# A change to a kernel

A Trainium2 kernel in raw Bass. Each change is traced through the code before it is run; then its result is given, and at the end why.

## The inputs

From the reference program:

~~~python
kernel_name = 'mk_xattn_ffn_d1_seqx_r8_7290b5'
~~~

The reference program's inputs, by name, type and shape:

~~~text
x: float32 [64, 64, 128]
ctx_1024: float32 [64, 64, 128]
L0_xattn_ln_g: float32 [128]
L0_xattn_ln_b: float32 [128]
L0_xattn_cln_g: float32 [128]
L0_xattn_cln_b: float32 [128]
L0_xattn_Wq: float32 [128, 1024]
L0_xattn_Wkv: float32 [128, 128]
L0_xattn_Wo: float32 [1024, 128]
L0_xattn_Wff1: float32 [128, 1024]
L0_xattn_Wff2: float32 [512, 128]
L0_ffn_ln1_g: float32 [128]
L0_ffn_ln1_b: float32 [128]
L0_ffn_ln2_g: float32 [128]
L0_ffn_ln2_b: float32 [128]
L0_ffn_wq: float32 [128, 128]
L0_ffn_bq: float32 [128]
L0_ffn_wk: float32 [128, 128]
L0_ffn_bk: float32 [128]
L0_ffn_wv: float32 [128, 128]
L0_ffn_bv: float32 [128]
L0_ffn_wo: float32 [128, 128]
L0_ffn_bo: float32 [128]
L0_ffn_gate_w: float32 [128, 8]
L0_ffn_gate_b: float32 [8]
L0_ffn_w1: float32 [8, 128, 512]
L0_ffn_b1: float32 [8, 512]
L0_ffn_w2: float32 [8, 512, 128]
L0_ffn_b2: float32 [8, 128]
~~~

## The kernel

This version passes the check below. Parts that the changes do not touch are left out, as marked.

~~~python
from contextlib import ExitStack
import concourse.bass as bass
from concourse import mybir
from concourse.alu_op_type import AluOpType as ALU
F32 = mybir.dt.float32
F32R = mybir.dt.float32r
I32 = mybir.dt.int32
ACT = mybir.ActivationFunctionType
AX_X = mybir.AxisListType.X
P = 128
SEQ = 64
PER_TILE = P // SEQ
TILES = 4
GT = TILES * P
GB = GT // SEQ
HEADS = 16
HP = HEADS // 2
D1 = 64
D2 = P // HEADS
QH = 4
QW = QH * D2
FF = 512
FC = FF // P
EXPERTS = 8
BLOCK = 128
BA = BLOCK // P
WIDE = 128
PAIRS = 3
EPS = 1e-5
SCALE1 = float(D1) ** -0.5
SCALE2 = float(D2) ** -0.5
LN_G, LN_B, CLN_G, CLN_B, LN1_G, LN1_B, LN2_G, LN2_B, BQ, BK = range(10)
EW1, EW2, EB1, EB2, EN = 0, FF, FF + FC * P, FF + FC * P + FC, FF + FC * P + FC + P
RN, RT, RI, ROW = 0, P, 2 * P, 2 * P + 1
RANKS_AT = 5
SLOTS = 6
def psum_uses(attn1, attn2, prepare):
    uses = []
# ... lines 39 to 43 left out
            uses += ["X0"]
        uses += [f"Q{h}" for h in range(HP)]
    if attn2:
        uses += ["H"]
    for p in range(TILES):
        if attn2 and p == 0:
            uses += ["k2", "q2", "v2a", "v2b"]
        if attn1:
            uses += [f"fg{p}", f"fh{p}"]
        if attn1 and p:
            uses += [f"o1a{p - 1}", f"o1b{p - 1}"]
        if attn2 and p:
            uses += [f"o2{p - 1}"]
    if attn1:
        uses += [f"o1a{TILES - 1}", f"o1b{TILES - 1}"]
    if attn2:
        uses += [f"o2{TILES - 1}", "O", "P"]
    if prepare:
        uses += ["X"]
    if attn2:
        uses += ["G"]
    if prepare:
        uses += ["C"]
    return [(name, at % 2) for at, name in enumerate(uses)]
MIDDLE_VECTOR_STEPS = 44
class Step:
    def __init__(self, g, attn1, attn2, prepare, route, before):
        self.g, self.attn1, self.attn2, self.prepare, self.route = g, attn1, attn2, prepare, route
        self.uses = psum_uses(attn1, attn2, prepare)
        self.used = [before(0), before(1)]
    def bank(self, name):
        return dict(self.uses)[name]
    def full(self, name):
        bank = self.bank(name)
        return self.used[bank] + [n for n, b in self.uses if b == bank].index(name) + 1
    def item1(self, p):
        return TILES * self.g + p
    def item2(self, p):
        return TILES * (self.g - 1) + p
def wait(engine, semaphore, value):
    if isinstance(value, int) and value <= 0:
        return
    engine.wait_ge(semaphore, value)
def build(nc, x, ctx_in, wq1, wk1, wv1, wo1, wff1, wff2, wq2, wk2, wv2, wo2, vectors, bv, bo, gate_w,
# ... lines 88 to 94 left out
    sorted_in = nc.dram_tensor("sorted_in", [idle_at + BLOCK, ROW], F32, kind="Internal").ap()
    es = ExitStack()
    with es:
        def sb(name, shape, dt=F32):
            return es.enter_context(nc.sbuf_tensor(name, shape, dt))
        def ps(name, shape):
            return es.enter_context(nc.psum_tensor(name, shape, F32))
        def sem(name):
            return es.enter_context(nc.semaphore(name))
        wq1_hi, wq1_lo = sb("wq1_hi", [P, HEADS * D1], F32R), sb("wq1_lo", [P, HEADS * D1], F32R)
        wff1_hi, wff1_lo = sb("wff1_hi", [P, 2 * FF], F32R), sb("wff1_lo", [P, 2 * FF], F32R)
        wk1_s = sb("wk1_s", [P, 2, D1])
        wv1_s = sb("wv1_s", [P, D1])
        wo1_s = sb("wo1_s", [P, HP, P])
        wff2_s = sb("wff2_s", [P, FC, P])
        wq2_s = sb("wq2_s", [P, P])
        wk2_s = sb("wk2_s", [P, P])
        wv2_s = sb("wv2_s", [P, P])
        wo2_s = sb("wo2_s", [P, P])
        vec = sb("vec", [P, 10])
        bv_s = sb("bv_s", [P, P])
        bo_s = sb("bo_s", [P, P])
        gw_s = sb("gw_s", [P, WIDE])
        gb_s = sb("gb_s", [P, EXPERTS])
# ... lines 119 to 151 left out
        pT2 = sb("pT2", [P, HP, P])
        yT = sb("yT", [P, GT])
        x1 = sb("x1", [P, TILES, P])
        z = sb("z", [P, TILES, P])
        hn = sb("hn", [P, TILES, P])
        hnT = sb("hnT", [P, GT])
        q2X = sb("q2X", [P, 2, TILES, P])
        k2X = sb("k2X", [P, 2, TILES, SEQ])
        v2block = sb("v2block", [P, GB, HP + PAIRS - 1, 2, D2 + 1])
        stage = sb("stage", [P, 2, 2 * HEADS * SEQ])
        kspread = stage[:, 0, 0:4 * QH * SEQ].rearrange("p (a s h j) -> p a s h j", a=2, s=2, h=QH)
        wq1_s, wff1_s = (stage[:, 0, i * 2 * FF:(i + 1) * 2 * FF] for i in range(2))
        o2 = sb("o2", [P, TILES, P])
        o2T = k2X[:].rearrange("p s t j -> p (s t j)")
        h2T = hnT
        max1 = sb("max1", [P, 2, HEADS])
        max2 = sb("max2", [P, 2, HEADS])
        sum1 = sb("sum1", [P, HEADS])
        inv1 = sb("inv1", [P, 2, HEADS])
        inv2 = sb("inv2", [P, 2, HEADS])
        rows_out = sb("rows_out", [P, TILES, ROW])
        logits = sb("logits", [P, TILES, EXPERTS])
        chosen_wide = sb("chosen_wide", [P, WIDE])
        chosen = chosen_wide[:, 0:TILES * EXPERTS].rearrange("p (t e) -> p t e", t=TILES)
        lmax = sb("lmax", [P, TILES])
        rank_count = sb("rank_count", [P, 2, TILES, EXPERTS])
# ... lines 178 to 199 left out
        def from_buffer(buffer, at, shape):
            names = "abcd"[:len(buffer.shape) - 1]
            flat = buffer[:].rearrange(f"p {' '.join(names)} -> p ({' '.join(names)})")
            if len(shape) == 1:
                return flat[:, at:at + shape[0]]
            return flat[:, at:at + shape[0] * shape[1]].rearrange("p (a b) -> p a b", a=shape[0])
# ... lines 206 to 213 left out
        shared = [ps(f"shared{i}", [P, GT]) for i in range(2)]
# ... lines 215 to 217 left out
        weights_in = sem("weights_in")
# ... lines 219 to 237 left out
        bank_full = [sem(f"bank_full{i}") for i in range(2)]
        bank_free = [sem(f"bank_free{i}") for i in range(2)]
# ... lines 240 to 251 left out
        spread_ready = sem("spread_ready")
# ... lines 253 to 274 left out
        FIRST = dict(attn1=True, attn2=False, prepare=True, route=False)
        SECOND = dict(attn1=True, attn2=True, prepare=True, route=False)
        MID = dict(attn1=True, attn2=True, prepare=True, route=True)
        LAST = dict(attn1=True, attn2=True, prepare=False, route=True)
        DRAIN = dict(attn1=False, attn2=True, prepare=False, route=True)
        ROUTE = dict(attn1=False, attn2=False, prepare=False, route=True)
        def in_bank(kind, b):
            return sum(bank == b for _, bank in psum_uses(kind["attn1"], kind["attn2"], kind["prepare"]))
        def first_step():
            return Step(0, before=lambda b: b, **FIRST)
        def second_step():
            return Step(1, before=lambda b: b + in_bank(FIRST, b), **SECOND)
        def at_middle(g, b):
            return b + in_bank(FIRST, b) + in_bank(SECOND, b) + (g - 2) * in_bank(MID, b)
        def middle_step(g):
            return Step(g, before=lambda b: at_middle(g, b), **MID)
        def last_step():
            return Step(groups - 1, before=lambda b: at_middle(groups - 1, b), **LAST)
        def drain_step():
            return Step(groups, before=lambda b: at_middle(groups - 1, b) + in_bank(LAST, b), **DRAIN)
        def route_step():
            return Step(groups + 1, before=lambda b: at_middle(groups - 1, b) + in_bank(LAST, b)
                        + in_bank(DRAIN, b), **ROUTE)
        def wait_read(engine, s, name):
            engine.wait_ge(bank_free[s.bank(name)], s.full(name))
        def group_rows(rows, g):
            return rows[:, bass.ds(g * TILES, TILES), :] if not isinstance(g, int) else \
                rows[:, g * TILES:(g + 1) * TILES, :]
        def run_pipeline(engine, body):
            body(first_step())
            body(second_step())
            with engine.Fori(2, groups - 1) as g:
                body(middle_step(g))
            body(last_step())
            body(drain_step())
            body(route_step())
        def buffers(s, which, p):
            own = int(which) - 1
            if not (s.attn1 and s.attn2) and p % 2:
                own = 1 - own
            return ((score1, prob1), (score2, prob2))[own]
        def transposes_before(s):
            if isinstance(s.g, int) and s.g == 0:
                return 0
            return TILES + (s.g - 1) * 2 * TILES
# ... lines 320 to 330 left out
        def tr_index(s, which, p):
            return transposes_before(s) + tr_order[(s.attn1, s.attn2)].index((which, p))
        def mid_bank(slot, c):
            at = c // 2 * GT + c % 2 * BLOCK
            return (score1, score2)[slot][:].rearrange("p h j -> p (h j)")[:, at:at + BLOCK]
        def turned_bank(slot):
            return transposed[:].rearrange("p h c -> p (h c)")[:, slot % 2 * GT:slot % 2 * GT + BLOCK]
        def y_bank(slot):
            return shared[slot % 2][:, 0:BLOCK]
        block = es.enter_context(nc.Block())
        WEIGHTS_IN = 16 * 18
        CONTEXT_IN = 16 * 4
        def for_blocks(engine, run):
            for s in range(SLOTS):
                run(s, s, 1)
            with engine.Fori(1, blocks // SLOTS) as i:
                for slot in range(SLOTS):
                    run(SLOTS * i + slot, slot, i + 1)
            for s in range(blocks // SLOTS * SLOTS, blocks):
                run(s, s % SLOTS, s // SLOTS + 1)
        def put_filling(engine, some):
            engine.wait_ge(filling_at_ready, 1)
            for e in some:
                at = engine.value_load(filling_at[0:1, e:e + 1], min_val=0, max_val=idle_at - BLOCK)
                engine.dma_start(sorted_in[bass.ds(at, BLOCK), :].rearrange("(p a) d -> p a d", p=P),
                                 filling[:]).then_inc(filled, 16)
        @block.sync
        def _(sp):
            xv = x.rearrange("(t p) d -> p t d", p=P)
            cv = ctx_in.rearrange("(t p) d -> p t d", p=P)
            sp.dma_start(x_s[:, 0:TILES, :], xv[:, 0:TILES, :]).then_inc(rows0_in, 16)
            sp.dma_start(c_s[:, 0:TILES, :], cv[:, 0:TILES, :]).then_inc(rows0_in, 16)
            sp.dma_start(vec[:], vectors).then_inc(context_in, 16)
            for half in range(2):
                sp.dma_start(wk1_s[:, half, :], wk1).then_inc(context_in, 16)
            sp.dma_start(wv1_s[:], wv1).then_inc(context_in, 16)
            sp.dma_start(wq1_s, wq1).then_inc(queries_in, 16)
            sp.dma_start(wff1_s, wff1).then_inc(queries_in, 16)
            sp.dma_start(wff2_s[:], wff2.rearrange("(c p) n -> p c n", p=P)).then_inc(weights_in, 16)
            sp.dma_start(wo1_s[:], wo1.rearrange("(c p) n -> p c n", p=P)).then_inc(weights_in, 16)
            for to, of in ((wq2_s, wq2), (wk2_s, wk2), (wv2_s, wv2), (wo2_s, wo2)):
                sp.dma_start(to[:], of).then_inc(weights_in, 16)
            for t in range(2):
                for b in range(PER_TILE):
                    for half in range(2):
                        rows, at = (PER_TILE * t + b) * QW, (2 * t + half) * QW
                        sp.dma_start(bias_qk[rows:rows + QW, half, :], vectors[at:at + QW, BQ:BK + 1]).then_inc(
                            weights_in, 16)
            sp.wait_ge(const_ready, 1)
            sp.dma_start(gw_s[:, 0:EXPERTS], gate_w).then_inc(weights_in, 16)
            for to, of in ((bv_s, bv), (bo_s, bo), (gb_s, gate_b)):
                sp.dma_start(to[:], of.partition_broadcast(P)).then_inc(weights_in, 16)
            sp.dma_start(x_s[:, TILES:, :], xv[:, TILES:, :]).then_inc(rows_in, 16)
            sp.dma_start(c_s[:, TILES:, :], cv[:, TILES:, :]).then_inc(rows_in, 16)
            sp.dma_start(sorted_in[idle_at:idle_at + BLOCK, :].rearrange("(p a) d -> p a d", p=P), filling[:]).then_inc(
                filled, 16)
            sp.dma_start(expert_all[:, apart:, :], experts[apart:].rearrange("e p n -> p e n")).then_inc(experts_in, 16)
            sp.wait_ge(next_rows, 2 * groups)
            sp.dma_start(expert_all[:, 0:apart, :], experts[0:apart].rearrange("e p n -> p e n")).then_inc(
                experts_in, 16)
            def load_block(s, slot, nth):
                wait(sp, y_ready, s - SLOTS + 1)
                at = sp.value_load(block_at_i[0:1, bass.ds(s, 1)], min_val=0, max_val=idle_at)
                if isinstance(s, int) and s == 0:
                    sp.wait_ge(scattered, 16 * tiles)
                    sp.wait_ge(filled, 16 * (1 + EXPERTS))
                sp.dma_start(block_rows[slot], sorted_in[bass.ds(at, BLOCK), :].rearrange(
                    "(p a) d -> p a d", p=P)).then_inc(block_in[slot], 16)
            put_filling(sp, range(0, EXPERTS, 2))
            sp.wait_ge(blocks_ready, 1)
            for_blocks(sp, load_block)
            for slot in range(SLOTS):
                sp.wait_ge(out_stored[slot], 16 * BA * len(range(slot, blocks, SLOTS)))
        @block.gpsimd
        def _(pool):
            steps = [0]
            def step(ins):
                steps[0] += 1
                ins.then_inc(const_step, 1)
                pool.wait_ge(const_step, steps[0])
            def inverse_root(which, n, ready, count, done):
                pool.wait_ge(ready, count)
                nc.gpsimd.tensor_tensor(rstd[which][:, 0:n], var[which][:, 0:n], minus_half[:, 0:n],
                                        ALU.pow).then_inc(done, 1)
            nc.gpsimd.memset(minus_half[:], -0.5).then_inc(half_ready, 1)
            nc.gpsimd.memset(ident[:], 0.0)
# ... lines 417 to 421 left out
            pool.wait_ge(half_ready, 1)
            inverse_root("next", 2 * TILES, next_var_ready, 1, next_rstd_ready)
            nc.gpsimd.memset(filling[:], 0.0)
            nc.gpsimd.memset(chosen_wide[:], 0.0)
            nc.gpsimd.memset(gw_s[:], 0.0)
            step(nc.gpsimd.memset(below[:], 1.0))
            for c in range(2):
                step(nc.gpsimd.memset(v2block[c * SEQ:(c + 1) * SEQ, :, 0:HP, c, D2:D2 + 1], 1.0))
            step(nc.gpsimd.affine_select(out=ident[:], in_=ident[:], compare_op=ALU.not_equal, fill=1.0,
                                         base=0, pattern=[[-1, P]], channel_multiplier=1))
            step(nc.gpsimd.affine_select(out=head_mask[:], in_=head_mask[:], compare_op=ALU.is_ge, fill=0.0,
                                         base=0, pattern=[[-D2, HEADS]], channel_multiplier=1))
            step(nc.gpsimd.affine_select(out=head_mask[:], in_=head_mask[:], compare_op=ALU.is_ge, fill=0.0,
                                         base=D2 - 1, pattern=[[D2, HEADS]], channel_multiplier=-1))
# ... lines 436 to 448 left out
            def spread(s, p):
                nc.gpsimd.tensor_tensor(
                    kspread[:, p % 2], k2X[:, :, None, p, :].to_broadcast([P, 2, QH, SEQ]),
                    own_head[:, None, :, None].to_broadcast([P, 2, QH, SEQ]), ALU.mult).then_inc(spread_ready, 1)
            def normalise(s, p):
                prob = buffers(s, "1", p)[1]
                pool.wait_ge(inv1_ready, s.item1(p) + 1)
                nc.gpsimd.tensor_tensor(prob[:], prob[:], inv1[:, p % 2, :, None].to_broadcast([P, HEADS, SEQ]),
                                        ALU.mult).then_inc(prob1_ready, 1)
            inverse_root("next", TILES, next_var_ready, 2, next_rstd_ready)
            def scatter(s):
                for t in range(TILES):
                    nc.gpsimd.indirect_dma_start(
                        out=sorted_in, out_offset=bass.IndirectOffsetOnAxis(ap=position_i[:, t:t + 1], axis=0),
                        in_=rows_out[:, t, :], in_offset=None).then_inc(scattered, 16)
            def body(s):
                if not (s.attn1 or s.attn2):
# ... lines 466 to 495 left out
            def block_out(s, slot, nth):
                pool.wait_ge(block_in[slot], 16 * nth)
                pool.wait_ge(expert_w_ready, s + 1)
                wait(pool, y_ready, s)
                rest = block_rows[slot][:, :, RT:RT + P]
                nc.gpsimd.tensor_tensor(rest, rest, expert_w[slot][:, None, EB2:EB2 + P].to_broadcast([P, BA, P]),
                                        ALU.add).then_inc(rest_ready, 1)
                if not (isinstance(s, int) and s == 0):
                    store(s - 1, (slot - 1) % SLOTS)
            def store(s, slot):
                for a in range(BA):
                    nc.gpsimd.indirect_dma_start(
                        out=out, out_offset=bass.IndirectOffsetOnAxis(ap=token_i[:, slot, a:a + 1], axis=0),
                        in_=y_rows[slot][:, a, :], in_offset=None, bounds_check=tokens - 1,
                        oob_is_err=False).then_inc(out_stored[slot], 16)
# ... lines 511 to 514 left out
        def _(act):
            def take(s, name):
                act.wait_ge(bank_full[s.bank(name)], s.full(name))
                return shared[s.bank(name)]
            def affine(to, bank, gain, bias):
                return nc.scalar.activation(to[:], bank[:], ACT.Identity, bias=vec[:, bias:bias + 1],
                                            scale=vec[:, gain:gain + 1])
            def free(s, name, ins):
                ins.then_inc(bank_free[s.bank(name)], 1)
            def copy_out(which, to, s, p):
                act.wait_ge(tr_full, tr_index(s, which, p) + 1)
                nc.scalar.copy(to[:, 0:HP // 2, :], transposed[:, 0:HP // 2, :])
                nc.scalar.copy(to[:, HP // 2:, :], transposed[:, HP // 2:, :]).then_inc(tr_free, 1)
            def out1(s, p):
                for b in range(PER_TILE):
                    bank = take(s, f"o1{'ab'[b]}{p}")
                    at = p * P + b * SEQ
                    free(s, f"o1{'ab'[b]}{p}",
                         nc.scalar.copy(oT[:, :, at:at + SEQ], bank[:].rearrange("p (h i) -> p h i", h=HP)))
            def normed(src, dst, at):
                for t in range(TILES):
                    last = nc.scalar.activation(dst[:, t, :], src[:, t, :], ACT.Identity,
                                                bias=shift_n["next"][:, at + t:at + t + 1],
                                                scale=rstd["next"][:, at + t:at + t + 1])
                return last
            def next_once(g):
                act.wait_ge(next_shift_ready, 2 * g + 1)
                normed(group_rows(x_s, g), xh, 0).then_inc(x_once, 1)
            def next_context(g):
                normed(group_rows(c_s, g), ch, TILES).then_inc(next_rows, 1)
            def next_twice(g):
                act.wait_ge(next_shift_ready, 2 * g + 2)
                normed(xh, xh, 0).then_inc(next_rows, 1)
# ... lines 548 to 554 left out
            def tanh(s, p):
                if p:
                    wait_read(act, s, f"fh{p - 1}")
                bank = take(s, f"fg{p}")
                nc.scalar.activation(tanh_g[:], bank[:], ACT.Tanh, scale=0.5).then_inc(tanh_done, 1)
            def route_in(s):
                act.wait_ge(ranks_full, s.g - 1)
                nc.scalar.copy(rank_count[:].rearrange("p w t e -> p w (t e)"), side_router[:, 0:2 * WIDE].rearrange(
                    "p (w n) -> p w n", w=2)[:, :, 0:TILES * EXPERTS]).then_inc(ranks_read, 1)
            def body(s):
# ... lines 565 to 633 left out
                if s.attn2:
                    copy_out("2", pT2, s, TILES - 1)
                if s.attn1:
                    out1(s, TILES - 1)
                if s.prepare:
                    next_twice(s.g + 1)
                if s.attn2:
                    free(s, "O", nc.scalar.copy(o2T[:], take(s, "O")[:]))
                if s.attn1:
                    act.wait_ge(y1_full, s.g + 1)
                    nc.scalar.copy(yT[:], side_y).then_inc(y1_read, 1)
                if s.prepare:
                    free(s, "X", affine(xnT, take(s, "X"), LN_G, LN_B))
                if s.attn2:
# ... lines 648 to 652 left out
            def expert_weights(s, slot):
                wait(act, y_ready, s - SLOTS + 1)
                e = act.value_load(block_expert_i[0:1, bass.ds(s, 1)], min_val=0, max_val=EXPERTS - 1)
                nc.scalar.copy(expert_w[slot], expert_all[:, bass.ds(e, 1), :].rearrange("p e n -> p (e n)")).then_inc(
                    expert_w_ready, 1)
            def turned_in(s, slot):
                act.wait_ge(block_turned, s + 1)
                nc.scalar.activation(blockT[slot % 2], turned_bank(slot), ACT.Identity,
                                     bias=vec[:, LN2_B:LN2_B + 1], scale=vec[:, LN2_G:LN2_G + 1]).then_inc(block_T, 1)
            def block_ahead(s, slot, nth):
                if not (isinstance(s, int) and s >= blocks - 1):
                    turned_in(s + 1, (slot + 1) % SLOTS)
                if not (isinstance(s, int) and s >= blocks - 2):
                    expert_weights(s + 2, (slot + 2) % SLOTS)
# ... lines 667 to 673 left out
        def _(dve):
            count = {"base": 0, "n": 0}
            def step(ins):
                count["n"] += 1
                ins.then_inc(dve_done, 1)
                dve.wait_ge(dve_done, count["base"] + count["n"])
            def statistics(which, tiles_of_rows, ready, count):
                for t, rows in enumerate(tiles_of_rows):
                    last = nc.vector.bn_stats(stat[which][:, t, :], rows)
                step(last)
                nc.vector.memset(carrier[:], 0.0)
                for t in range(len(tiles_of_rows)):
                    last = nc.vector.bn_aggr(mv[which][:, t, :], stat[which][:, t, :])
                step(last)
                n = len(tiles_of_rows)
                nc.vector.tensor_scalar(var[which][:, 0:n], mv[which][:, 0:n, 1], EPS, None, ALU.add).then_inc(ready, 1)
                dve.wait_ge(ready, count)
            def tiles_in(rows):
                return [rows[:, t, :] for t in range(TILES)]
            def norm(src, dst, count):
                statistics("rows", tiles_in(src), var_ready, count)
                return normed(src, dst, count)
            def normed(src, dst, count):
                dve.wait_ge(rstd_ready, count)
                for t in range(TILES):
                    last = nc.vector.tensor_scalar(dst[:, t, :], src[:, t, :], mv["rows"][:, t, 0:1],
                                                   rstd["rows"][:, t:t + 1], ALU.subtract, ALU.mult)
                return last
            def next_shift(n, count):
                dve.wait_ge(next_rstd_ready, count)
                nc.vector.scalar_tensor_tensor(out=shift_n["next"][:, 0:n], in0=mv["next"][:, 0:n, 0], scalar=-1.0,
                                               in1=rstd["next"][:, 0:n], op0=ALU.mult,
                                               op1=ALU.mult).then_inc(next_shift_ready, 1)
                dve.wait_ge(next_shift_ready, count)
            def next_first(g):
                wait(dve, next_rows, 2 * g)
                statistics("next", tiles_in(group_rows(x_s, g)) + tiles_in(group_rows(c_s, g)), next_var_ready,
                           2 * g + 1)
            def next_second(g):
                dve.wait_ge(x_once, g + 1)
                dve.wait_ge(next_rows, 2 * g + 1)
                statistics("next", tiles_in(xh), next_var_ready, 2 * g + 2)
            def less_max(score, mx, prob, free_sem):
                step(nc.vector.reduce_max(mx, score[:], AX_X))
                nc.vector.tensor_tensor(prob[:], score[:], mx[:, :, None].to_broadcast([P, HEADS, SEQ]),
                                        ALU.subtract).then_inc(free_sem, 1)
            def invert_sum(prob, sm, inv, ready):
                step(nc.vector.reduce_sum(sm[:], prob[:], AX_X))
                nc.vector.reciprocal(inv, sm[:]).then_inc(ready, 1)
            for q in range(P // QW):
                for b in range(PER_TILE):
# ... lines 725 to 730 left out
            def split(whole, hi, lo, count):
                nc.vector.tensor_copy(hi[:], whole).then_inc(hi_done, 1)
                dve.wait_ge(hi_done, count)
                nc.vector.tensor_tensor(lo[:], whole, hi[:].bitcast(F32), ALU.subtract).then_inc(weights_split, 1)
# ... lines 735 to 737 left out
            def split_x(s, name):
                wait_read(dve, s, name)
                step(nc.vector.tensor_copy(xnT_hi[:], xnT[:]))
                nc.vector.tensor_tensor(xnT_lo[:], xnT[:], xnT_hi[:].bitcast(F32), ALU.subtract).then_inc(
                    xnT_lo_ready, 1)
            def values2_in(s):
                for half, name in enumerate(("v2a", "v2b")):
                    dve.wait_ge(bank_full[s.bank(name)], s.full(name))
                    bank = shared[s.bank(name)][:].rearrange("p (b h c d) -> p b h c d", b=GB // 2, h=HP, c=2)
                    bias = bv_s[:].rearrange("p (h c d) -> p h c d", h=HP, c=2)
                    to = v2block[:, half * GB // 2:(half + 1) * GB // 2, 0:HP, :, 0:D2]
                    for c in range(2):
                        rows = slice(c * SEQ, (c + 1) * SEQ)
                        last = nc.vector.tensor_tensor(
                            to[rows, :, :, c, :], bank[rows, :, :, c, :],
                            bias[rows, None, :, c, :].to_broadcast([SEQ, GB // 2, HP, D2]), ALU.add)
                    last.then_inc(bank_free[s.bank(name)], 1)
            def out2(s, p):
                dve.wait_ge(bank_full[s.bank(f"o2{p}")], s.full(f"o2{p}"))
                bank = shared[s.bank(f"o2{p}")][:, 0:HP * PER_TILE * 2 * (D2 + 1)].rearrange(
                    "p (h b c d) -> p h b c d", h=HP, b=PER_TILE, c=2)
                inv = inv2[:, p % 2].rearrange("p (h c) -> p h c", h=HP)
                to = o2[:, p, :].rearrange("p (h c d) -> p h c d", h=HP, c=2)
                for b in range(PER_TILE):
                    rows = slice(b * SEQ, (b + 1) * SEQ)
                    last = nc.vector.reciprocal(inv[rows], bank[rows, :, b, :, D2])
                step(last)
                for b in range(PER_TILE):
                    rows = slice(b * SEQ, (b + 1) * SEQ)
                    last = nc.vector.tensor_tensor(to[rows], bank[rows, :, b, :, 0:D2],
                                                   inv[rows][:, :, :, None].to_broadcast([SEQ, HP, 2, D2]), ALU.mult)
                last.then_inc(bank_free[s.bank(f"o2{p}")], 1)
            def gated(s, p):
                dve.wait_ge(tanh_done, s.item1(p) + 1)
                fg, fh = s.bank(f"fg{p}"), s.bank(f"fh{p}")
                ins = nc.vector.scalar_tensor_tensor(out=tanh_g[:], in0=tanh_g[:], scalar=1.0,
                                                     in1=shared[fg][:], op0=ALU.add, op1=ALU.mult)
                ins.then_inc(bank_free[fg], 1)
                wait_read(dve, s, f"fg{p}")
                dve.wait_ge(bank_full[fh], s.full(f"fh{p}"))
                ins = nc.vector.tensor_tensor(ffT[:, p, :], tanh_g[:], shared[fh][:], ALU.mult)
                ins.then_inc(bank_free[fh], 1)
            def choose(s):
                dve.wait_ge(logits_full, s.g - 1)
                step(nc.vector.tensor_tensor(
                    logits[:], side_router[:, 0:TILES * EXPERTS].rearrange("p (t e) -> p t e", t=TILES),
                    gb_s[:, None, :].to_broadcast([P, TILES, EXPERTS]), ALU.add))
                over = lmax[:, :, None].to_broadcast([P, TILES, EXPERTS])
                step(nc.vector.reduce_max(lmax[:], logits[:], AX_X))
                step(nc.vector.tensor_tensor(chosen, logits[:], over, ALU.is_equal))
                step(nc.vector.tensor_tensor(chosen, chosen, first_wins[:, None, :].to_broadcast([P, TILES, EXPERTS]),
                                             ALU.mult))
                step(nc.vector.reduce_max(lmax[:], chosen, AX_X))
                nc.vector.tensor_tensor(chosen, chosen, over, ALU.is_equal).then_inc(chosen_ready, 1)
            def positions(s):
                dve.wait_ge(ranks_read, s.g - 1)
                dve.wait_ge(chosen_ready, s.g - 1)
                for t in range(TILES):
                    step(nc.vector.tensor_tensor(next_at[:, t + 1], next_at[:, t], rank_count[:, 1, t], ALU.add))
                step(nc.vector.tensor_tensor(spots[:], next_at[:, 0:TILES], rank_count[:, 0], ALU.add))
                step(nc.vector.tensor_tensor(spots[:], spots[:], chosen, ALU.mult))
                step(nc.vector.reduce_sum(position[:], spots[:], AX_X))
                nc.vector.tensor_copy(position_i[:], position[:]).then_inc(positions_ready, 1)
                step(nc.vector.tensor_copy(next_at[:, 0], next_at[:, TILES]))
# ... lines 802 to 814 left out
                    statistics("rows", tiles_in(x1), var_ready, 3 * g + 1)
# ... lines 816 to 872 left out
                    ins = nc.vector.tensor_tensor(z[:], z[:], shared[s.bank("P")][:].rearrange(
                        "p (t d) -> p t d", t=TILES), ALU.add)
# ... lines 875 to 926 left out
            def output(s, slot):
                dve.wait_ge(rest_ready, s + 1)
                dve.wait_ge(y_full, s + 1)
                nc.vector.tensor_tensor(y_rows[slot], y_bank(slot).rearrange("p (a d) -> p a d", a=BA),
                                        block_rows[slot][:, :, RT:RT + P], ALU.add).then_inc(y_ready, 1)
# ... lines 932 to 934 left out
        def _(pe):
            def claim(s, name):
                b = s.bank(name)
                wait(pe, bank_free[b], s.full(name) - 1)
                return shared[b]
            def done(s, name, ins):
                ins.then_inc(bank_full[s.bank(name)], 1)
            def turn(bank, rows):
                for t in range(TILES):
                    last = nc.tensor.transpose(bank[:, t * P:(t + 1) * P], rows[:, t, :], ident[:])
                return last
            def mm(to, lhsT, rhs, start=True, stop=True):
                return nc.tensor.matmul(to, lhsT, rhs, start=start, stop=stop)
            def mm_x(bank, hi, lo, at):
                mm(bank[:], hi[:, at:at + P], xnT_hi[:], stop=False)
                mm(bank[:], hi[:, at:at + P], xnT_lo[:], start=False, stop=False)
                return mm(bank[:], lo[:, at:at + P], xnT_hi[:], start=False)
            def rows_twice(to, T, b, w):
                for half in range(2):
                    last = mm(to[half * SEQ:(half + 1) * SEQ], T[:, b * SEQ:(b + 1) * SEQ], w)
                return last
            def scores1(s, p):
                score = buffers(s, "1", p)[0]
                wait(pe, score1_free, s.item1(p) - (0 if s.attn2 else 1))
                for h in range(HP):
                    if p == 0 and h >= HP - 2:
                        wait_read(pe, s, f"Q{h}")
                    for b in range(PER_TILE):
                        at = p * P + b * SEQ
                        last = mm(score[b * SEQ:(b + 1) * SEQ, 2 * h:2 * h + 2, :], qT[:, h, at:at + SEQ],
                                  kblock[:, PER_TILE * p + b])
                last.then_inc(score1_full, 1)
            def scores2(s, p):
                score = buffers(s, "2", p)[0]
                wait(pe, score2_free, s.item2(p) - (0 if s.attn1 else 1))
                if s.route and not s.attn1:
                    pe.wait_ge(ranks_read, s.g - 1)
                pe.wait_ge(spread_ready, s.item2(p) + 1)
                for half in range(2):
                    for t in range(2):
                        rows, h = slice(t * P // 2, (t + 1) * P // 2), (2 * t + half) * QH
                        last = mm(score[:, h:h + QH, :], q2X[rows, half, p, :], kspread[rows, p % 2, half])
                last.then_inc(score2_full, 1)
            def turn_probs(which, s, p):
                prob = buffers(s, which, p)[1]
                ready, item = (prob1_ready, s.item1(p)) if which == "1" else (exp2_done, s.item2(p))
                pe.wait_ge(ready, item + 1)
                wait(pe, tr_free, tr_index(s, which, p))
                for h in range(HP):
                    last = nc.tensor.transpose(transposed[:, h, :], prob[:, 2 * h:2 * h + 2, :], ident[:])
                last.then_inc(tr_full, 1)
            def values1(s, p):
                pe.wait_ge(tr_free, tr_index(s, "1", p) + 1)
                for b in range(PER_TILE):
                    name = f"o1{'ab'[b]}{p}"
                    bank = claim(s, name)
                    done(s, name, mm(bank[:], vblock[:, PER_TILE * p + b], pT1[:, :, b * SEQ:(b + 1) * SEQ]))
            def values2(s, p):
                if p == 0:
                    for name in ("v2a", "v2b"):
                        wait_read(pe, s, name)
                pe.wait_ge(tr_free, tr_index(s, "2", p) + 1)
                bank = claim(s, f"o2{p}")
                own = PER_TILE * 2 * (D2 + 1)
                for h in range(HP):
                    last = mm(bank[:, h * own:(h + PAIRS) * own], pT2[:, h, :],
                              v2block[:, PER_TILE * p:PER_TILE * (p + 1), h:h + PAIRS].rearrange(
                                  "p b h c d -> p h b (c d)"))
                done(s, f"o2{p}", last)
            pe.wait_ge(const_ready, 1)
            pe.wait_ge(next_rows, 1)
            turn(shared[1], ch).then_inc(bank_full[1], 1)
            pe.wait_ge(context_in, CONTEXT_IN)
            def body(s):
                def ranks():
                    pe.wait_ge(chosen_ready, s.g - 1)
                    mm(side_router[:, 0:WIDE], below[:], chosen_wide[:])
                    mm(side_router[:, WIDE:2 * WIDE], ones[:, 0:P], chosen_wide[:]).then_inc(ranks_full, 1)
                if s.attn2:
                    if not s.attn1:
                        for b in range(2):
                            pe.wait_ge(bank_free[b], s.used[b])
                    pe.wait_ge(y1_read, s.g)
                    done(s, "Y", turn(claim(s, "Y"), yT[:].rearrange("p (t d) -> p t d", t=TILES)))
                if s.attn1:
                    for b in range(2):
                        wait(pe, bank_free[b], s.used[b])
                    done(s, "K", mm(claim(s, "K")[:], wk1_s[:].rearrange("p a d -> p (a d)"), cnT[:]))
                    bank = claim(s, "V")
# ... lines 1024 to 1049 left out
                def project2():
# ... lines 1051 to 1055 left out
                            for t in range(2):
                                for b in range(PER_TILE):
                                    to, of = (PER_TILE * t + b) * QW, (2 * t + half) * QW
                                    last = mm(bank[to:to + QW, half * GT // 2:(half + 1) * GT // 2],
                                              w[:, of:of + QW], rows[:, :, b, :])
                        done(s, name, last)
                    for half, name in enumerate(("v2a", "v2b")):
                        bank = claim(s, name)
                        for b in range(GB // 2):
                            last = rows_twice(bank[:, b * P:(b + 1) * P], hnT, half * GB // 2 + b, wv2_s[:])
                        done(s, name, last)
                alone = not (s.attn1 and s.attn2)
                if s.attn1 and alone:
                    scores1(s, 0)
                    pe.wait_ge(weights_in, WEIGHTS_IN)
                    pe.wait_ge(half_w, 1)
                for p in range(TILES):
# ... lines 1073 to 1099 left out
                if s.attn2 and alone:
                    values2(s, TILES - 2)
                def w_part(chunks):
                    if s.attn1:
                        for c in chunks:
                            lhsT, rhs = (wff2_s[:, c, :], ffT[:, c, :]) if c < FC else \
                                (wo1_s[:, c - FC, :], oT[:, c - FC, :])
                            last = mm(side_y, lhsT, rhs, start=(c == 0), stop=(c == FC + HP - 1))
                        if chunks[-1] == FC + HP - 1:
                            last.then_inc(y1_full, 1)
# ... lines 1110 to 1121 left out
                if s.attn1:
                    for name in (f"o1a{TILES - 1}", f"o1b{TILES - 1}"):
                        wait_read(pe, s, name)
                w_part(range(FC, FC + 2))
                if s.attn2:
                    wait_read(pe, s, f"o2{TILES - 1}")
                    done(s, "O", turn(claim(s, "O"), o2))
                w_part(range(FC + 2, FC + 3))
                if s.attn2:
                    wait_read(pe, s, "O")
                    bank = claim(s, "P")
                    for t in range(TILES):
                        last = mm(bank[:, t * P:(t + 1) * P], o2T[:, t * P:(t + 1) * P], wo2_s[:])
                    done(s, "P", last)
                w_part(range(FC + 3, FC + HP))
                if s.prepare:
                    pe.wait_ge(next_rows, 2 * s.g + 4)
                    done(s, "X", turn(claim(s, "X"), xh))
                if s.attn2:
                    pe.wait_ge(h2_ready, s.g)
                    done(s, "G", turn(claim(s, "G"), rows_out[:, :, RN:RN + P]))
# ... lines 1143 to 1152 left out
            def turn_block(s, slot, nth):
                pe.wait_ge(block_in[slot], 16 * nth)
                wait(pe, block_T, s - 1)
                for a in range(BA):
                    last = nc.tensor.transpose(turned_bank(slot)[:, a * P:(a + 1) * P], block_rows[slot][:, a, RN:RN + P],
                                               ident[:])
                last.then_inc(block_turned, 1)
            def output(s, slot):
                wait(pe, y_ready, s - 1)
                w = expert_w[slot]
                for a in range(BA):
                    for c in range(FC):
                        if a == 0:
                            pe.wait_ge(mid_ready, FC * s + c + 1)
                        last = mm(y_bank(slot)[:, a * P:(a + 1) * P], mid[slot % 2][:, c, a * P:(a + 1) * P],
                                  w[:, EW2 + c * P:EW2 + (c + 1) * P], start=(c == 0), stop=(c == FC - 1))
                last.then_inc(y_full, 1)
            def one_block(s, slot, nth):
# ... lines 1171 to 1173 left out
                pe.wait_ge(block_T, s + 1)
                wait(pe, mid_ready, FC * (s - 1))
                w = expert_w[slot]
                for c in range(FC):
# ... lines 1178 to 1185 left out
def kernel(**inputs):
# ... lines 1187 to 1208 left out
    for name, v in laid.items():
        v = np.ascontiguousarray(v)
        arrays[f"in_{name}"] = v
        args.append(nc.dram_tensor(f"in_{name}", v.shape, mybir.dt.from_np(v.dtype), kind="ExternalInput").ap())
    args.append(nc.dram_tensor("out_x", arrays["in_x"].shape, F32, kind="ExternalOutput").ap())
# ... lines 1214 to 1217 left out
~~~

## The check

Each version is built for the chip and then run in the instruction-level simulator with its race detector on. The run must end, and the outputs must be finite and agree with the reference within bounds. A version can fail by a data race, a semaphore race, a deadlock, NaN or inf, wrong values, a read of memory that it has not written, or a refusal by the build. The simulator fills memory that was never written with NaN and refuses most reads of bytes that still belong to an earlier tile.

## Change 1, to the kernel above

~~~diff
--- before.py
+++ after.py
@@ -25,7 +25,8 @@
 BLOCK = 128
 BA = BLOCK // P
 WIDE = 128
-PAIRS = 3
+QUADS = 4
+QCOLS = P // QUADS
 EPS = 1e-5
 SCALE1 = float(D1) ** -0.5
 SCALE2 = float(D2) ** -0.5
@@ -47,7 +48,7 @@
         uses += ["H"]
     for p in range(TILES):
         if attn2 and p == 0:
-            uses += ["k2", "q2", "v2a", "v2b"]
+            uses += ["k2", "q2", "v2"]
         if attn1:
             uses += [f"fg{p}", f"fh{p}"]
         if attn1 and p:
@@ -57,7 +58,7 @@
     if attn1:
         uses += [f"o1a{TILES - 1}", f"o1b{TILES - 1}"]
     if attn2:
-        uses += [f"o2{TILES - 1}", "O", "P"]
+        uses += [f"o2{TILES - 1}", "P"]
     if prepare:
         uses += ["X"]
     if attn2:
@@ -109,7 +110,7 @@
         wff2_s = sb("wff2_s", [P, FC, P])
         wq2_s = sb("wq2_s", [P, P])
         wk2_s = sb("wk2_s", [P, P])
-        wv2_s = sb("wv2_s", [P, P])
+        wv2_s = sb("wv2_s", [P, 2, HP, D2])
         wo2_s = sb("wo2_s", [P, P])
         vec = sb("vec", [P, 10])
         bv_s = sb("bv_s", [P, P])
@@ -157,18 +158,18 @@
         hnT = sb("hnT", [P, GT])
         q2X = sb("q2X", [P, 2, TILES, P])
         k2X = sb("k2X", [P, 2, TILES, SEQ])
-        v2block = sb("v2block", [P, GB, HP + PAIRS - 1, 2, D2 + 1])
+        v2block = sb("v2block", [P, GB, QUADS, 2, 2, 2, D2])
+        sum_cols = sb("sum_cols", [P, 2, 2, 2, D2])
         stage = sb("stage", [P, 2, 2 * HEADS * SEQ])
         kspread = stage[:, 0, 0:4 * QH * SEQ].rearrange("p (a s h j) -> p a s h j", a=2, s=2, h=QH)
         wq1_s, wff1_s = (stage[:, 0, i * 2 * FF:(i + 1) * 2 * FF] for i in range(2))
-        o2 = sb("o2", [P, TILES, P])
-        o2T = k2X[:].rearrange("p s t j -> p (s t j)")
+        o2T = stage[:, 1, 0:GT]
         h2T = hnT
         max1 = sb("max1", [P, 2, HEADS])
         max2 = sb("max2", [P, 2, HEADS])
         sum1 = sb("sum1", [P, HEADS])
         inv1 = sb("inv1", [P, 2, HEADS])
-        inv2 = sb("inv2", [P, 2, HEADS])
+        inv2 = stage[:, 1, GT:GT + P]
         rows_out = sb("rows_out", [P, TILES, ROW])
         logits = sb("logits", [P, TILES, EXPERTS])
         chosen_wide = sb("chosen_wide", [P, WIDE])
@@ -338,7 +339,7 @@
         def y_bank(slot):
             return shared[slot % 2][:, 0:BLOCK]
         block = es.enter_context(nc.Block())
-        WEIGHTS_IN = 16 * 18
+        WEIGHTS_IN = 16 * 19
         CONTEXT_IN = 16 * 4
         def for_blocks(engine, run):
             for s in range(SLOTS):
@@ -368,8 +369,10 @@
             sp.dma_start(wff1_s, wff1).then_inc(queries_in, 16)
             sp.dma_start(wff2_s[:], wff2.rearrange("(c p) n -> p c n", p=P)).then_inc(weights_in, 16)
             sp.dma_start(wo1_s[:], wo1.rearrange("(c p) n -> p c n", p=P)).then_inc(weights_in, 16)
-            for to, of in ((wq2_s, wq2), (wk2_s, wk2), (wv2_s, wv2), (wo2_s, wo2)):
+            for to, of in ((wq2_s, wq2), (wk2_s, wk2), (wo2_s, wo2)):
                 sp.dma_start(to[:], of).then_inc(weights_in, 16)
+            for c in range(2):
+                sp.dma_start(wv2_s[:, c], wv2.rearrange("r (h c d) -> c r h d", c=2, d=D2)[c]).then_inc(weights_in, 16)
             for t in range(2):
                 for b in range(PER_TILE):
                     for half in range(2):
@@ -425,8 +428,10 @@
             nc.gpsimd.memset(chosen_wide[:], 0.0)
             nc.gpsimd.memset(gw_s[:], 0.0)
             step(nc.gpsimd.memset(below[:], 1.0))
+            step(nc.gpsimd.memset(sum_cols[:], 0.0))
             for c in range(2):
-                step(nc.gpsimd.memset(v2block[c * SEQ:(c + 1) * SEQ, :, 0:HP, c, D2:D2 + 1], 1.0))
+                for odd in range(2):
+                    step(nc.gpsimd.memset(sum_cols[c * SEQ:(c + 1) * SEQ, odd, odd, c, :], 1.0))
             step(nc.gpsimd.affine_select(out=ident[:], in_=ident[:], compare_op=ALU.not_equal, fill=1.0,
                                          base=0, pattern=[[-1, P]], channel_multiplier=1))
             step(nc.gpsimd.affine_select(out=head_mask[:], in_=head_mask[:], compare_op=ALU.is_ge, fill=0.0,
@@ -637,8 +642,6 @@
                     out1(s, TILES - 1)
                 if s.prepare:
                     next_twice(s.g + 1)
-                if s.attn2:
-                    free(s, "O", nc.scalar.copy(o2T[:], take(s, "O")[:]))
                 if s.attn1:
                     act.wait_ge(y1_full, s.g + 1)
                     nc.scalar.copy(yT[:], side_y).then_inc(y1_read, 1)
@@ -741,32 +744,22 @@
                 nc.vector.tensor_tensor(xnT_lo[:], xnT[:], xnT_hi[:].bitcast(F32), ALU.subtract).then_inc(
                     xnT_lo_ready, 1)
             def values2_in(s):
-                for half, name in enumerate(("v2a", "v2b")):
-                    dve.wait_ge(bank_full[s.bank(name)], s.full(name))
-                    bank = shared[s.bank(name)][:].rearrange("p (b h c d) -> p b h c d", b=GB // 2, h=HP, c=2)
-                    bias = bv_s[:].rearrange("p (h c d) -> p h c d", h=HP, c=2)
-                    to = v2block[:, half * GB // 2:(half + 1) * GB // 2, 0:HP, :, 0:D2]
-                    for c in range(2):
-                        rows = slice(c * SEQ, (c + 1) * SEQ)
+                dve.wait_ge(bank_full[s.bank("v2")], s.full("v2"))
+                bank = shared[s.bank("v2")][:].rearrange("p (b q o d) -> p b q o d", b=GB, q=QUADS, o=2)
+                bias = bv_s[:].rearrange("p (q o c d) -> p q o c d", q=QUADS, o=2, c=2)
+                for c in range(2):
+                    rows = slice(c * SEQ, (c + 1) * SEQ)
+                    for odd in range(2):
                         last = nc.vector.tensor_tensor(
-                            to[rows, :, :, c, :], bank[rows, :, :, c, :],
-                            bias[rows, None, :, c, :].to_broadcast([SEQ, GB // 2, HP, D2]), ALU.add)
-                    last.then_inc(bank_free[s.bank(name)], 1)
+                            v2block[rows, :, :, odd, odd, c, :], bank[rows, :, :, odd, :],
+                            bias[rows, None, :, odd, c, :].to_broadcast([SEQ, GB, QUADS, D2]), ALU.add)
+                last.then_inc(bank_free[s.bank("v2")], 1)
             def out2(s, p):
                 dve.wait_ge(bank_full[s.bank(f"o2{p}")], s.full(f"o2{p}"))
-                bank = shared[s.bank(f"o2{p}")][:, 0:HP * PER_TILE * 2 * (D2 + 1)].rearrange(
-                    "p (h b c d) -> p h b c d", h=HP, b=PER_TILE, c=2)
-                inv = inv2[:, p % 2].rearrange("p (h c) -> p h c", h=HP)
-                to = o2[:, p, :].rearrange("p (h c d) -> p h c d", h=HP, c=2)
-                for b in range(PER_TILE):
-                    rows = slice(b * SEQ, (b + 1) * SEQ)
-                    last = nc.vector.reciprocal(inv[rows], bank[rows, :, b, :, D2])
-                step(last)
-                for b in range(PER_TILE):
-                    rows = slice(b * SEQ, (b + 1) * SEQ)
-                    last = nc.vector.tensor_tensor(to[rows], bank[rows, :, b, :, 0:D2],
-                                                   inv[rows][:, :, :, None].to_broadcast([SEQ, HP, 2, D2]), ALU.mult)
-                last.then_inc(bank_free[s.bank(f"o2{p}")], 1)
+                bank = shared[s.bank(f"o2{p}")]
+                step(nc.vector.reciprocal(inv2[:], bank[:, P:2 * P]))
+                nc.vector.tensor_tensor(o2T[:, p * P:(p + 1) * P], bank[:, 0:P], inv2[:], ALU.mult).then_inc(
+                    bank_free[s.bank(f"o2{p}")], 1)
             def gated(s, p):
                 dve.wait_ge(tanh_done, s.item1(p) + 1)
                 fg, fh = s.bank(f"fg{p}"), s.bank(f"fh{p}")
@@ -991,15 +984,20 @@
                     done(s, name, mm(bank[:], vblock[:, PER_TILE * p + b], pT1[:, :, b * SEQ:(b + 1) * SEQ]))
             def values2(s, p):
                 if p == 0:
-                    for name in ("v2a", "v2b"):
-                        wait_read(pe, s, name)
+                    wait_read(pe, s, "v2")
                 pe.wait_ge(tr_free, tr_index(s, "2", p) + 1)
                 bank = claim(s, f"o2{p}")
-                own = PER_TILE * 2 * (D2 + 1)
-                for h in range(HP):
-                    last = mm(bank[:, h * own:(h + PAIRS) * own], pT2[:, h, :],
-                              v2block[:, PER_TILE * p:PER_TILE * (p + 1), h:h + PAIRS].rearrange(
-                                  "p b h c d -> p h b (c d)"))
+                for b in range(PER_TILE):
+                    for odd in range(2):
+                        for q in range(QUADS):
+                            mm(bank[q * QCOLS:(q + 1) * QCOLS, b * SEQ:(b + 1) * SEQ],
+                               v2block[:, PER_TILE * p + b, q, odd].rearrange("p o c d -> p (o c d)"),
+                               pT2[:, 2 * q + odd, b * SEQ:(b + 1) * SEQ], start=(odd == 0), stop=(odd == 1))
+                for odd in range(2):
+                    for q in range(QUADS):
+                        last = mm(bank[q * QCOLS:(q + 1) * QCOLS, P:2 * P],
+                                  sum_cols[:, odd].rearrange("p o c d -> p (o c d)"), pT2[:, 2 * q + odd, :],
+                                  start=(odd == 0), stop=(odd == 1))
                 done(s, f"o2{p}", last)
             pe.wait_ge(const_ready, 1)
             pe.wait_ge(next_rows, 1)
@@ -1059,11 +1057,12 @@
                                     last = mm(bank[to:to + QW, half * GT // 2:(half + 1) * GT // 2],
                                               w[:, of:of + QW], rows[:, :, b, :])
                         done(s, name, last)
-                    for half, name in enumerate(("v2a", "v2b")):
-                        bank = claim(s, name)
-                        for b in range(GB // 2):
-                            last = rows_twice(bank[:, b * P:(b + 1) * P], hnT, half * GB // 2 + b, wv2_s[:])
-                        done(s, name, last)
+                    bank = claim(s, "v2")
+                    for b in range(GB):
+                        for c in range(2):
+                            last = mm(bank[c * SEQ:(c + 1) * SEQ, b * HP * D2:(b + 1) * HP * D2],
+                                      hnT[:, b * SEQ:(b + 1) * SEQ], wv2_s[:, c].rearrange("p h d -> p (h d)"))
+                    done(s, "v2", last)
                 alone = not (s.attn1 and s.attn2)
                 if s.attn1 and alone:
                     scores1(s, 0)
@@ -1125,15 +1124,11 @@
                 w_part(range(FC, FC + 2))
                 if s.attn2:
                     wait_read(pe, s, f"o2{TILES - 1}")
-                    done(s, "O", turn(claim(s, "O"), o2))
-                w_part(range(FC + 2, FC + 3))
-                if s.attn2:
-                    wait_read(pe, s, "O")
                     bank = claim(s, "P")
                     for t in range(TILES):
                         last = mm(bank[:, t * P:(t + 1) * P], o2T[:, t * P:(t + 1) * P], wo2_s[:])
                     done(s, "P", last)
-                w_part(range(FC + 3, FC + HP))
+                w_part(range(FC + 2, FC + HP))
                 if s.prepare:
                     pe.wait_ge(next_rows, 2 * s.g + 4)
                     done(s, "X", turn(claim(s, "X"), xh))
~~~

### Trace

1. The hunks, in order.
- `PAIRS` goes; `QUADS = 4` and `QCOLS = 32` arrive.
- `psum_uses`: `v2a`, `v2b` become `v2`; `O` is dropped.
- `wv2_s` becomes [P,2,8,8].
- `v2block` becomes [P,8,4,2,2,2,8]; `sum_cols` [P,2,2,2,8] is new; `o2` goes; `o2T` and `inv2` become slices of `stage[:, 1]`.
- `WEIGHTS_IN` becomes 16*19; two DMAs load `wv2_s`.
- Pool: ones go into `sum_cols`, no longer into `v2block`.
- ACT: the copy of `O` goes.
- DVE: `values2_in` and `out2` are rewritten.
- PE: `values2`, the v2 part of `project2`, and the tail around `P` are rewritten.

2. Bank parity. `at % 2` restarts at each step. `v2` in place of two names flips every later name up to `o23`; dropping `O` flips back, so `P`, `X`, `G`, `C` keep their old banks. The relative order k2, q2, v2, fg0, fh0 alternates: v2 shares k2's bank, fg0 follows q2, and fh0 follows v2. Every count comes from `full` and `in_bank`, both derived from the same list. The fixed `turn(shared[1], ch)` belongs to FIRST, whose list has no attn2 names. PE claims k2, q2, v2 and later o23, P in list order. The parity question closes on `return [(name, at % 2) ...]`.

3. Could fh0 now wait for a consumer that comes later? fh0's claim needs v2 freed by DVE `values2_in`. Before, fg0 and fh0 needed v2a and v2b freed by the same function. No new cycle appears. The DVE call order in `body` is left out but untouched.

4. Semaphore count for weights. Old: wff2, wo1, four, eight `bias_qk`, gate, three = 18. New: 2 + 3 + 2 + 8 + 1 + 3 = 19. It agrees.

5. The `wv2` DMA. `"r (h c d) -> c r h d"` with c=2, d=8 gives h=8; `[c]` is [128,8,8] and `wv2_s[:, c]` is [128,8,8]. The SBUF partition is dim 0, runs are 32 B, and the last dim is contiguous. Legal.

6. v2 projection. For b=0, c=0: rows 0:64, columns 0:64; for b=7, c=1: rows 64:128, columns 448:512. The bank is filled to 512 fp32 exactly. Each matmul is its own group with start and stop, so clearing bits across the bank harms nothing. Partition c*64+j, column (b,h,d), holds v for head 2h+c, key j.

7. `values2_in`. The bank view (b q o d) = 8·4·2·8 = 512. Output `v2block[rows, :, :, odd, odd, c, :]` is [64,8,4,8]; the bias view (q o c d) broadcasts to the same. Three free dims each, starts at partitions 0 or 64 alike, and one PSUM input. Head = 2(2q+odd)+c matches the bias column q*32+odd*16+c*8+d. The increment sits on the last of four instructions in one in-order queue. The write waits on `bank_full` of v2, issued by PE after the previous step's `values2`, and matmuls complete in order, so the previous step's reads of `v2block` are over.

8. `values2`. Output rows q*32..+32, so start partitions are 0, 32, 64, 96; M=32, K=128. For b=0: odd=0 starts all four quadrants, odd=1 adds to them. For b=1, start clears bits of the whole bank in each quadrant. Does that damage b=0? Those sums are complete and only bits are cleared; the Trainium skill's PSUM page says data stays. Then columns 128:256: odd=0 starts, odd=1 adds. No two groups are open together in one quadrant. The bank's 256 read columns are all written.

9. Meaning. Row q*32+o*16+c*8+d, column b*64+i, receives only terms with o=odd and partition half c, provided the remaining `v2block` elements are zero. That is feature order of the heads. The sum columns use `sum_cols[c half, odd, odd, c, :] = 1`, so each row gets its own head's denominator. `o2T` is then [feature, row], which is what `o2T[:, t*P:(t+1)*P]` against `wo2_s` needs.

10. Zeros of `v2block`: who writes them? The old code also read pads and off-diagonal c columns, so a fill existed; its line is left out and untouched. It cannot name `PAIRS`, which is gone. Its exact range is not printed.

11. `sum_cols`: zero fill and then four memsets of 1.0, each inside `step`, which waits for completion. PE begins with `wait_ge(const_ready, 1)`; the increment is in left-out lines following these.

12. `out2`. Reciprocal reads PSUM [128,128] into `inv2`, and `step` waits before the multiply reads it. The multiply has one PSUM and one SBUF input. `inv2` loses its `p % 2` halves: can reciprocal p+1 overwrite it while multiply p reads? Both are on DVE, and the Vector page says the next op does not start until the pipeline empties; its warning concerns read after write, which `step` covers. This remains a small risk where two `out2` calls might be adjacent.

13. `MIDDLE_VECTOR_STEPS = 44`. Old `out2` had one `step`, new `out2` has one; `values2_in` had none and has none. 44 holds.

14. `o2T` ordering. PE reads it after `wait_read(pe, s, "o23")`; the claim of `P` waits for all earlier frees of the other bank, so all four column blocks are covered. The next step's `out2` write comes after DVE's `P` add in its own queue, and that add consumes PE's finished product.

15. Other owners of `stage[:, 1]`. `kspread` needs 2·2·4·64 = 1024 floats of half 0; `wq1_s` and `wff1_s` fill half 0 to 2048. `o2T` takes 0:512 and `inv2` 512:640 of half 1, so they are disjoint. Any use for expert blocks is left out; those start after the drain step, where ACT's `G` depends on `h2_ready`, behind `P`.

16. `from_buffer` has names for at most four free dims through `"abcd"`, while `v2block` now has six. If a left-out line carves expert storage out of `v2block`, the build would raise. No printed call shows that, so this stays a doubt only.

17. Removed waits: ACT's take of `O`, PE's `wait_read` of `O`. They guarded `o2T` in `k2X`, which is no longer aliased. ACT's next action waits `y1_full`, or in the drain step `G`, by itself. `w_part` ranges now run FC..FC+2 and FC+2..FC+HP, so every chunk appears once and `y1_full` fires once.

18. Space: v2block +608 floats, sum_cols +64, o2 −512, inv2 −32, net +128 floats = 512 B per partition. Small growth; the total cannot be formed.

19. Weighing. No printed line yields a fault. The riskiest new access is `o2T` and `inv2` in `stage[:, 1]`, closed on the printed side by the half-0 extents of `kspread`, `wq1_s` and `wff1_s`; next is the rank of `v2block` in `from_buffer`. The forecast is a pass, with the left-out aliasing as the main doubt.

Verdict before the run: it passes the check (chance of passing: 77 in 100).

### Result

The version failed with a data race.

~~~text
RaceCondition: Single-core race (core 0)
READ(q2X) without proper synchronization with prior op WRITE(q2X) which is Activation instruction #559, but this READ is only synchronized with Activation instructions through #558.
Prior Instruction I-1436 : ACT Activation wait:S[bank_full1]>=149 out=[dt.float32@q2X_set:[[1024, 128], [128, 4], [1, 64]]] in=[dt.float32@shared1_set:[[512, 128], [1, 256]], dt.float32@bias_q_set:[[4, 128], [1, 1]], dt.float32@own_half_set:[[2, 128], [1, 1]], 0] func=ActivationFunctionType.Identity 
Current Instruction I-5197 :  PE Matmult wait:S[spread_ready]>=29 out=[dt.float32@score2_set:[[1024, 128], [1, 256]]] in=[dt.float32@stage_set:[[4096, 64], [1, 256]], dt.float32@q2X_set:[[1024, 64], [1, 128]]] start_tensor_calc=True stop_tensor_calc=True tile_size=(64, 128) tile_position=(0, 0) 
~~~

## Trying a fix

PE's `scores2` matmul, waiting for `spread_ready>=29`, reads `q2X` while it is synchronised with ACT only through #558; #559 is the write. From `item2`, 29 means p = 0 at g = 8, likely the drain step. Before the change PE claimed k2, q2, v2a, v2b on alternating banks, so claiming v2b required the free of q2 and ordered PE behind the writes to `q2X`. Now v2 shares k2's bank, and the next name on q2's bank is fg0 or, without attn1, o20. `values2` claims o20 only after the scores. `spread_ready` covers `kspread`, made from `k2X`, and does not cover `q2X`. The change from two value banks to one set this off. The repair must give the first `scores2` its own wait for q2's read; later tiles follow it in PE order.

~~~diff
--- before.py
+++ after.py
@@ -963,4 +963,6 @@
                 if s.route and not s.attn1:
                     pe.wait_ge(ranks_read, s.g - 1)
+                if p == 0:
+                    wait_read(pe, s, "q2")
                 pe.wait_ge(spread_ready, s.item2(p) + 1)
                 for half in range(2):
~~~

The wait restores, at the reader, what claiming v2b used to supply, for every kind of step. It should not deadlock, since PE waited for this free before the scores in the old order. Later increments on that bank come from a use whose claim already needed q2's free, so the count is safe. The remaining risks are that the free likely sits on the last write of `q2X`, and a later fault from reuse of `stage` after the drain. Chance of passing: 84 in 100.

The patched version failed with a data race.

~~~text
RaceCondition: Single-core race (core 0)
WRITE(stage) without proper synchronization with prior op READ(stage) which is DVE instruction #1085, but this WRITE is only synchronized with DVE instructions through #1084.
Prior Instruction I-2985 : DVE TensorTensor wait:S[dve_done]>=334 out=[dt.float32@stage_set+2304:[[4096, 128], [1, 128]]] in=[dt.float32@shared1_set:[[512, 128], [1, 128]], dt.float32@stage_set+2560:[[4096, 128], [1, 128]]] op=AluOpType.mult  update:S[bank_free1]++1
Current Instruction I-2987 : DVE Reciprocal wait:S[bank_full0]>=159 out=[dt.float32@stage_set+2560:[[4096, 128], [1, 128]]] in=[dt.float32@shared0_set+128:[[512, 128], [1, 128]]]  update:S[dve_done]++1
~~~

### A second try, on top of the first

The first fault is gone, and one that it hid now shows, which step 12 had left as a small risk. DVE #1085, I-2985, writes `stage` at 2304 = 2048 + 2·128, the `o2T` columns of p = 2, and reads `inv2` at 2048 + 512 = 2560. I-2987 is the reciprocal of p = 3, writing 2560 while synchronised only through #1084. `step` waits for the reciprocal, not for the multiply, which increments `bank_free1`; waiting for `bank_full0` says nothing of it. The old `inv2[:, p % 2]` kept adjacent calls apart, and the change dropped that half. In the drain step, likely the one here, no `gated` call comes between. A repair can supply a wait for each multiply, or two halves again. The wait, as in `gated`, needs no more of `stage`.

~~~diff
--- before.py
+++ after.py
@@ -761,4 +761,5 @@
                 nc.vector.tensor_tensor(o2T[:, p * P:(p + 1) * P], bank[:, 0:P], inv2[:], ALU.mult).then_inc(
                     bank_free[s.bank(f"o2{p}")], 1)
+                wait_read(dve, s, f"o2{p}")
             def gated(s, p):
                 dve.wait_ge(tanh_done, s.item1(p) + 1)
~~~

Each `out2` now ends only when its multiply has freed the bank, so the next reciprocal may overwrite `inv2`, within a step and across steps. The increment precedes the wait in the same queue, so no deadlock follows; later increments of that bank stand behind a claim that needs this one. `dve_done` and its 44 steps are unchanged, as is the space. What remains is a fault in the tail or in the expert blocks that the race hid. Chance of passing: 86 in 100.

The patched version passed the check.

The pass confirms both waits together on the simulator; a chip was not run. The patch cures both races and keeps every part of change 1, `inv2` as one buffer included. The wait at the end of `out2` also holds back DVE work that does not touch `inv2`, so that overlap is given up. The tries guessed at the left-out call order of `body`. No other printed place calls for mending.

## Why change 1 failed

The case of `q2X` is decided by the architecture page of the Trainium skill: the engines run in parallel unless a semaphore orders them. The protection had been incidental, the equality of `full("v2b") - 1` and `full("q2")`.

The second race has its own rule: `step` waits for the instruction given to it and the DVE ones before it, not for the one after. The Vector page's pipeline sentence is no licence here, since it adds that a next op that is not held starts earlier. Before the change, `p % 2` gave adjacent calls different halves, and the `step` of the call between them covered the last reader of each half. In steps with `attn1`, `gated` also waits on its own `bank_free` increment, likely between two `out2` calls; the drain has none.

A chip has the same gap at `q2X` and could read old values, though Pool's spread may usually hide it. At `inv2` the reader and the next writer stand in one in-order Vector queue; the run shows only that the simulator asks for a wait there, not that a chip would give wrong values.

The trace in hindsight. Step 2 checked only counts and parity ("The parity question closes on `return [(name, at % 2) ...]`"), and step 3 looked only for a cycle. Both took bank claims to order only bank reuse. Step 17 listed the removed waits around `O` but omitted the claim of `v2b`, and no step visited `scores2`. Listing the waits there would have shown that none names the writer of `q2X`.

Step 12 named the second race and left it as "a small risk where two `out2` calls might be adjacent". The printed `psum_uses` gives the order of the banks, not of the calls on DVE. The second message settles adjacency for p = 2 and p = 3: the multiply is I-2985, DVE #1085, and the next reciprocal is I-2987, synchronised only through #1084. Step 19 wrote "No printed line yields a fault", which is false: `out2` in the diff has one `inv2` and no wait after the multiply, and the waits printed in `scores2` do not name q2. The forecast's main doubt, left-out aliasing, was not where either fault lay. The space recount in step 18, +128 floats, holds.

To carry over. When a change drops or merges names in an alternating bank sequence, work out which earlier consumer each removed claim waited for, and find another wait before every read of the SBUF data that consumer wrote, in each step kind, the drain included. When it also drops a buffer's second half, find a wait between the last reader and the next writer, even on one engine.
